# A change to a kernel

A Trainium2 kernel in raw Bass. Each change is traced through the code before it is run; then its result is given, and at the end why.

## The kernel

This version passes the check below. Parts that the changes do not touch are left out, as marked.

~~~python
from contextlib import ExitStack
import numpy as np
import concourse.bass as bass
from concourse import mybir
from concourse.alu_op_type import AluOpType as ALU
ACT = mybir.ActivationFunctionType
F32 = mybir.dt.float32
BF16 = mybir.dt.bfloat16
I32 = mybir.dt.int32
AX = mybir.AxisListType.X
B, N, W = 4, 1024, 128
P = 128
T = N // P
HALF = 512
# ... lines 15 to 28 left out
STACK = DK * 6
PIECES_M = 2
HALVES = 2 * NGRP
UNITS = HALVES * T
MPH = 32
AHEAD = MPH + 6
CATCH_UP = 8
HL, DL, WIN = 8, 64, 64
INNER = HL * DL
# ... lines 38 to 40 left out
KEYS = 2 * WIN
# ... lines 42 to 47 left out
def build(nc, d, out):
    with ExitStack() as ctx:
# ... lines 50 to 53 left out
        PS = ctx.enter_context(nc.psum_tensor("PS", [P, 8, HALF], F32))
        def pair(i):
            return PS[:, i:i + 2, :].rearrange("p a n -> p (a n)")
        res = {}
        for name, shape, dt in RESIDENT:
            res[name] = sb(name, [P] + list(shape), dt)
        ident, upper, ones = res["ident"], res["upper"], res["ones"]
# ... lines 61 to 69 left out
        sc = sb("sc", [P, 16])
# ... lines 71 to 73 left out
        x_in = sb("x_in", [P, T, W])
        xf = sb("xf", [P, T, W])
        s_at = sb("s_at", [P, T, W])
# ... lines 77 to 79 left out
        tmp = sb("tmp", [P, T, W])
        tmp2 = sb("tmp2", [P, T, W])
# ... lines 82 to 91 left out
        used = [0]
        def take(shape, dt=F32, at=None):
            n = int(np.prod(shape))
            words = n if dt == F32 else (n + 1) // 2
            if at is None:
                at = used[0]
                used[0] += words
            assert at + words <= 22272, (shape, at, words)
            v = arena[:, at:at + words]
            if dt == BF16:
                v = v.bitcast(BF16)
            names = " ".join(f"d{i}" for i in range(len(shape)))
            return v.rearrange(f"p ({names}) -> p {names}", **{f"d{i}": s for i, s in enumerate(shape)})
# ... lines 105 to 114 left out
        used[0] = 0
# ... lines 116 to 133 left out
        used[0] = 0
        hs = take([8, HALF])
        ym = take([4, T // 2, W])
        used[0] = l0_end
# ... lines 138 to 152 left out
        used[0] = 0
        QS = take([NGRP, 2, N], BF16)
        KS = take([NGRP, 2, N], BF16)
        vaug = take([T, H1, 32])
        pb_at = used[0]
        pb = take([8, N])
        at = pb_at
        qkf = take([2, N], F32, at); at += 2 * N
        qkr = take([2, N], F32, at); at += 2 * N
        qk3 = take([2, 3, N], BF16, at)
        on = tmp[:].rearrange("p t w -> p (t w)")
        den_t = tmp2[:].rearrange("p t w -> p (t w)")
        o_t = xT[:]
        mxp = take([2, GH, T // 2, 2])
        mneg = take([2, MPH // 2])
# ... lines 168 to 174 stand in the diff
        rq = take([T, 2 * HL])
        rqt = take([T, 2 * HL])
# ... lines 177 to 192 stand in the diff
        names = """out_gone xnT_ps xnT lg clipped ex c3 c3T_ps c3T rs den_ps ab ab3 ab3T_ps ab3T v_ps vsb x_ps cv sm bx_ps bsb ax_ps t1 ub o s_ps s
# ... lines 194 to 200 stand in the diff
        S = {n: sem(n) for n in names}
        go, x_loaded, out_done, xn_tiles = sem("go"), sem("x_loaded"), sem("out_done"), sem("xn_tiles")
        S0 = {n: sem(n) for n in "w_loaded k_loaded one_set one_w dve0 act0 u_ready sn p_ps p_read2".split()}
        def stepper(eng, s):
            n = [0]
            def link(ins):
                n[0] += 1
                ins.then_inc(s, 1)
                eng.wait_ge(s, n[0])
# ... lines 210 to 240 left out
        def bc(v, shape, axis):
            return v.unsqueeze(axis).broadcast_to(shape)
# ... lines 243 to 247 left out
        def _(sp):
# ... lines 249 to 258 left out
            sp.dma_start(x_in[:], d["x"][0].rearrange("(t p) w -> p t w", p=P)).then_inc(x_loaded, 16)
            sp.sem_inc(S["out_gone"], 1)
            with sp.Fori(0, B) as b:
# ... lines 262 to 275 left out
                def load_max(h):
# ... lines 277 to 283 left out
                    rows = scr_m[h % 2].rearrange("i (s r n) -> r i s n", r=2, n=HALF)
                    for r in range(2):
                        sp.dma_start(QS[64 * r + STACK:64 * r + STACK + PIECES_M, g, :, HALF * hq:HALF * hq + HALF],
                                     rows[r]).then_inc(S["m_row"], 16)
# ... lines 288 to 299 left out
                        load_group(2 + h // 2)
                    if h >= 3 and h % 2 == 1:
                        move_out((h - 3) // 2)
                move_out(NGRP - 1)
# ... lines 304 to 326 stand in the diff
                sp.dma_start(ob_, tmp2[:]).then_inc(out_done, 16)
                sp.wait_ge(S["arrive"], ENGINES)
                for n in names:
                    if n not in l0_names:
# ... lines 331 to 336 left out
        def _(pool):
            with pool.Fori(0, B) as b:
# ... lines 339 to 350 left out
                pool.memset(vaug[:, :, :, DK:32], 1.0).then_inc(S["cleared"], 1)
# ... lines 352 to 359 left out
                        pool.tensor_tensor(zz[:, half], src[:, half], ym[:, m % 4], ALU.add).then_inc(S["z"], 1)
                pool.wait_ge(S["xaT_ps"], T)
                pool.tensor_tensor(xa[:], xa[:], bc(res["bo"][:], [P, T, W], 1), ALU.add).then_inc(S["xab"], 1)
# ... lines 363 to 384 stand in the diff
                        pool.wait_ge(S["s1"], 1)
                        pool.tensor_tensor(s1[:], s1[:], bc(res["ln_beta"][:], [P, T, W], 1), ALU.add)\
                            .then_inc(S["s1"], 1)
                    pool.wait_ge(S["xf"], (2 * l + 1) * T)
                    pool.wait_ge(S["hT"], 4 * l + 4)
                    pool.tensor_tensor(tmp2[:], xf[:], bc(res["b2f"][:, l], [P, T, W], 1), ALU.add)\
# ... lines 391 to 393 left out
        def _(act):
            act.wait_ge(S0["dve0"], 1)
            for i in range(2):
                for c in range(CH):
# ... lines 398 to 401 left out
                    act.activation(sinb[:, n % 2], u_a[:, n % 2], ACT.Sin, scale=6.283185).then_inc(S0["sn"], 1)
# ... lines 403 to 408 left out
            act.activation(p2e[:], p2s, ACT.Exp).then_inc(S0["act0"], 1)
            act.wait_ge(S0["act0"], 3)
            with act.Fori(0, B) as b:
                link = stepper(act, S["act_step"])
                for i in range(2):
                    act.wait_ge(S["xnT_ps"], 4 * i + 4)
                    act.copy(xT[:, i * HALF:i * HALF + HALF], PS[:, 6 + i, :]).then_inc(S["xnT"], 1)
                act.wait_ge(S["clipped"], 1)
                act.activation(ex, cl, ACT.Exp).then_inc(S["ex"], 1)
                def move_v(c):
# ... lines 419 to 422 left out
                    act.copy(vsb[:, c % 2], pair(0)).then_inc(S["vsb"], 1)
                for i in range(2):
                    act.wait_ge(S["xrT_ps"], 4 * i + 4)
                    act.activation(xr0T[:, i * HALF:i * HALF + HALF], PS[:, 6 + i, :], ACT.Identity,
                                   scale=res["norm_w"][:, 0:1]).then_inc(S["xrT"], 1)
                act.wait_ge(S["c3T_ps"], 1)
                act.copy(cross3T[0:PCS * H0], PS[0:PCS * H0, 2:4, :].rearrange("p a n -> p (a n)")).then_inc(S["c3T"], 1)
                move_v(0)
                act.wait_ge(S["ab3T_ps"], 1)
                act.copy(AB3T, pair(4)).then_inc(S["ab3T"], 1)
                act.wait_ge(S["bx_ps"], 1)
                act.copy(bsb[:, 0], pair(6)).then_inc(S["bsb"], 1)
                move_v(1)
                move_v(2)
                for c in range(1, CH):
# ... lines 438 to 440 left out
                    act.copy(bsb[:, c % 2], pair(4)).then_inc(S["bsb"], 1)
# ... lines 442 to 444 left out
                act.activation(re, re, ACT.Exp).then_inc(S["rt_ex"], 1)
                for k in range(2 * LOOPS):
                    for e in range(E):
                        if k in (1, 2) and e == 3:
                            hf = (k + 1) % 2
                            act.wait_ge(S["xrT_ps"], 8 + 4 * k)
                            act.activation(xT[:, HALF * hf:HALF * hf + HALF], PS[:, up_bank("xT", k + 1, 0), :],
                                           ACT.Identity, scale=res["norm_w"][:, 0:1]).then_inc(S["xrT"], 1)
# ... lines 453 to 463 left out
                        if k in (1, 2) and e == 5:
                            half = slice(T // 2 * ((k + 1) % 2), T // 2 * ((k + 1) % 2) + T // 2)
                            act.wait_ge(S["rt_in"], k + 1)
                            act.activation(re[:, half], re[:, half], ACT.Exp).then_inc(S["rt_ex"], 1)
                        if k == 3 and e == 3:
                            act.wait_ge(S["z"], 3 * E)
                            act.activation(tmp[:, 0:T // 2], zz[:, 0:T // 2], ACT.Silu).then_inc(S["g0"], 1)
                act.wait_ge(S["z"], 4 * E)
                act.activation(tmp[:, T // 2:T], zz[:, T // 2:T], ACT.Silu).then_inc(S["g0"], 1)
                for i in range(2):
                    act.wait_ge(S["xaT_ps"], 4 * i + 4)
                    act.copy(xT[:, i * HALF:i * HALF + HALF], PS[:, i, :]).then_inc(S["xaT"], 1)
                for qk in range(2):
                    act.wait_ge(S["q_ps" if qk == 0 else "k_ps"], 1)
                    if qk == 0:
                        act.activation(qkf[:, 0], pair(2), ACT.Identity, bias=bqc, scale=cq).then_inc(S["qkf"], 1)
                    else:
                        act.activation(qkf[:, 1], pair(4), ACT.Identity, bias=res["bk"][:, 0:1]).then_inc(S["qkf"], 1)
                for qk in range(2):
                    act.wait_ge(S["qkf"], qk + 1)
                    act.copy(qk3[:, qk, 0], qkf[:, qk]).then_inc(S["bf1"], 1)
                for qk in range(2):
                    act.wait_ge(S["r1"], qk + 1)
                    act.copy(qk3[:, qk, 1], qkr[:, qk]).then_inc(S["bf2"], 1)
# ... lines 488 to 495 left out
                for n in range(2 * UNITS + 3):
                    if n < 2 * UNITS:
# ... lines 498 to 500 left out
                        act.activation(pb[:, n % 8], pair(2 * (n % 2)), ACT.Exp).then_inc(S["p"], 1)
                    if n >= 16 and n % 16 == 2:
# ... lines 503 to 507 left out
                        act.copy(on[:, HALF * hq:HALF * hq + HALF], PS[:, 4, :]).then_inc(S["on"], 1)
                for l in range(DEPTH):
                    for i in range(2):
                        act.wait_ge(S["hT_ps"], 16 * l + 4 * i + 4)
# ... lines 512 to 562 stand in the diff
                                       bias=res["ln_b"][:, l:l + 1], scale=res["ln_g"][:, l:l + 1])\
                            .then_inc(S["hT"], 1)
                    for i, (c, m) in enumerate(HC):
# ... lines 566 to 569 left out
                        act.activation(gl[0:m, n % 2], PS[0:m, 3:5, :].rearrange("p a n -> p (a n)"), ACT.Gelu,
                                       bias=res["b1g"][0:m, l * 3 + i:l * 3 + i + 1]).then_inc(S["gl"], 1)
                act.wait_ge(S["xf"], 2 * T * DEPTH)
                act.activation(tmp[:], xf[:], ACT.Silu).then_inc(S["gfin"], 1)
                meet(act, b)
        @block.vector
        def _(dve):
            dve.memset(one_f, 1.0).then_inc(S0["one_set"], 1)
            dve.memset(sc[:], 0.0).then_inc(S0["dve0"], 1)
# ... lines 579 to 581 left out
            dve.wait_ge(S0["one_w"], 16 * H1)
            k0 = [1]
            def link(ins):
# ... lines 585 to 590 stand in the diff
            pa = res["pos_ab"]
            link(dve.tensor_scalar(pa[:], pa[:], 1.0 / TWO_PI, None, ALU.mult))
            for i in range(2):
# ... lines 594 to 603 left out
            link(dve.tensor_scalar(sc[:, 5:6], rby[:, 2:3], PM, 1.0, ALU.mult, ALU.add))
# ... lines 605 to 671 left out
            with dve.Fori(0, B) as b:
# ... lines 673 to 711 left out
                    link(dve.tensor_tensor(c2, c2, bc(res["before"][:], sq4, 1), ALU.mult))
# ... lines 713 to 828 left out
                for qk in range(2):
                    dve.wait_ge(S["bf1"], qk + 1)
                    dve.tensor_tensor(qkr[:, qk], qkf[:, qk], qk3[:, qk, 0], ALU.subtract).then_inc(S["r1"], 1)
                for i in range(2):
                    dve.wait_ge(S["v1_ps"], 1)
                    dve.wait_ge(S["cleared"], 1)
# ... lines 835 to 838 left out
                for qk in range(2):
                    dve.wait_ge(S["bf2"], qk + 1)
                    dve.tensor_tensor(qk3[:, qk, 2], qkr[:, qk], qk3[:, qk, 1], ALU.subtract).then_inc(S["bf3"], 1)
                def max_rows(h):
                    rows = slice(0, MPH // 2)
# ... lines 844 to 866 left out
                def shifted_half(l):
                    dve.memset(hT[64:P, 0:1], 0.0).then_inc(S["hT_late"], 1)
                    for i in range(2):
                        dve.wait_ge(S["hT_ps"], 16 * l + 4 * i + 4)
                        n = HALF - i
                        dve.tensor_copy(hT[64:P, HALF * i + 1:HALF * i + 1 + n], PS[64:P, 1 + i, 0:n])\
                            .then_inc(S["hT_late"], 1)
                shifted_half(0)
                dve.wait_ge(S["on_moved"], 128 * NGRP)
                link(dve.reciprocal(den_t, den_t))
# ... lines 877 to 879 left out
                link(dve.tensor_tensor(tmp.rearrange("p t w -> p (t w)"), pair(6), xa.rearrange("p t w -> p (t w)"),
                                       ALU.add))
                layer_norm(tmp, s1, epsr, "x2")
                dve.wait_ge(S["x2"], T)
                for l in range(DEPTH):
                    xs = xn2 if l == 0 else xf
                    if l:
# ... lines 887 to 900 stand in the diff
                            o = qk_b[u % 2].rearrange("p (q h f c) -> p q h f c", q=2, h=HL, f=2)[:, :, :, hf]
                            v = qk_ps.rearrange("p (q h f c) -> p q h f c", q=2, h=HL, f=2)[:, :, :, 1 - hf]
# ... lines 903 to 927 stand in the diff
                    def late_stats(t):
                        if t < T - 1:
                            dve.wait_ge(S["hsh"], 32 * (l * (T - 1) + t + 1))
                            dve.wait_ge(S["hcp_v"], (T + 1) * l + t + 1)
# ... lines 932 to 969 stand in the diff
                    dve.tensor_copy(tmp[:, T - 1, 64:W], PS[:, 7, W:W + 64]).then_inc(S["hcp_v"], 1)
                    link(late_stats(T - 1))
                    norm_scales(None, 1e-5)
                    norm_apply(tmp, s_at, S["ffn_tile"])
                    if l == DEPTH - 1:
                        dve.wait_ge(x_loaded, b * 16 + 32)
                        dve.wait_ge(S["ffn_tile"], T * DEPTH)
                        norm_scales(x_in, 1e-5)
                    for i, (c, m) in enumerate(HC):
# ... lines 979 to 987 left out
                    for i in range(2):
# ... lines 989 to 991 left out
                        dve.tensor_tensor(o, v, PS[:, 7 if i == 0 else 0, :], ALU.add).then_inc(S["xf"], T // 2)
                    dve.wait_ge(S["xf"], 2 * T * (l + 1))
# ... lines 994 to 996 left out
                dve.tensor_tensor(tmp2[:], tmp[:], x1[:], ALU.add).then_inc(S["obuf"], 1)
                meet(dve, b)
        @block.tensor
        def _(pe):
            def mm(o, w, v, start=True, stop=True, **kw):
                return pe.matmul(o, w, v, start=start, stop=stop, **kw)
# ... lines 1003 to 1018 left out
            with pe.Fori(0, B) as b:
# ... lines 1020 to 1045 left out
                mm(PS[:, 5, 0:T * H0], ones[:], rsum, start=False).then_inc(S["den_ps"], 1)
# ... lines 1047 to 1118 left out
                for k in range(2 * LOOPS):
                    if k >= 2:
                        pe.wait_ge(S["xrT"], k + 1)
                    for e in range(E):
                        if k in (1, 2) and e == 3:
                            up_free(up_at["xT", k + 1, 0])
                            hf = (k + 1) % 2
                            for t in range(T // 2):
                                pe.wait_ge(S["xr"], 4 + 4 * k + t + 1)
                                pe.transpose(PS[:, up_bank("xT", k + 1, 0), P * t:P * t + P],
                                             tmp2[:, T // 2 * hf + t], ident[:]).then_inc(S["xrT_ps"], 1)
# ... lines 1130 to 1162 left out
                def maxima(lo, hi):
                    for m in range(lo, min(hi, MPH * HALVES), 2):
# ... lines 1165 to 1172 left out
                        for r in range(2):
                            rows = slice(64 * r, 64 * r + STACK)
# ... lines 1175 to 1186 left out
                for n in range(2 * UNITS + 3):
                    if n < 2 * UNITS:
# ... lines 1189 to 1196 left out
                        for r in range(2):
                            rows = slice(64 * r, 64 * r + STACK + PIECES_M)
# ... lines 1199 to 1217 left out
                def out_products():
                    pe.wait_ge(S["otn"], 1)
                    for t in range(T):
                        ins = mm(PS[:, 6 + t // 4, W * (t % 4):W * (t % 4) + W], o_t[:, P * t:P * t + P], res["wo1"][:])
                    ins.then_inc(S["op_ps"], 1)
                for l in range(DEPTH):
                    xs = xn2 if l == 0 else xf
                    if l:
                        pe.wait_ge(S["xf"], 2 * T * l)
                    else:
                        pe.wait_ge(S["xn2"], T)
                    transposes(xs, 1, None, "hT_ps")
                    pe.wait_ge(S["hT"], 4 * l + 2)
                    pe.wait_ge(S["hT_late"], 3 * l + 3)
                    if l == 0:
# ... lines 1233 to 1262 stand in the diff
                        for c in range(4):
                            for b2 in range(2):
# ... lines 1265 to 1324 stand in the diff
                    transposes(s_at, 1, "ffn_tile", "hT_ps", base=T * l)
                    pe.wait_ge(S["hT"], 4 * l + 4)
                    def second(k):
                        pe.wait_ge(S["hg"], 3 * l + k + 1)
                        c, m = HC[k]
                        for t in range(T):
                            ins = mm(PS[:, 7 if t < 4 else 0, W * (t % 4):W * (t % 4) + W], hg[0:m, k, P * t:P * t + P],
# ... lines 1332 to 1335 left out
                    for i, (c, m) in enumerate(HC):
# ... lines 1337 to 1398 left out
def layouts(i):
    f = np.float32
    def rows(v):
# ... lines 1402 to 1442 left out
def kernel(**inputs):
# ... lines 1444 to 1452 left out
    d["scr_m"] = nc.dram_tensor("scr_m", (2, PIECES_M, GH * HALF), BF16, kind="Internal").ap()
# ... lines 1454 to 1457 left out
~~~

## The check

Each version is built for the chip and then run in the instruction-level simulator with its race detector on. The run must end, and the outputs must be finite and agree with the reference within bounds. A version can fail by a data race, a semaphore race, a deadlock, NaN or inf, wrong values, a read of memory that it has not written, or a refusal by the build. The simulator fills memory that was never written with NaN and refuses most reads of bytes that still belong to an earlier tile. The race detector takes semaphore waits and drains, with what follows from them, as order. Queue order serves between TensorE's matmuls and transposes, except in the row-tile case below; on another engine it does not order a compute instruction's write after an earlier compute instruction's read, whatever the distance. It also counts as data races, when nothing orders them, two engines on one PSUM bank and 32-partition quadrant, reads included; two matmuls from different row tiles of one tiling mode into one bank and quadrant; and two Pool instructions in which different Q7 cores both read or both write the same 16 partitions, the cores being counted from each operand's start partition. A wait on an engine's compute instruction covers its earlier compute instructions. Most reads of SBUF or PSUM bytes last written under another tensor's name are refused, padding included.

## Change 1, to the kernel above

~~~diff
--- before.py
+++ after.py
@@ -168,7 +168,7 @@
         msp = take([2, PIECES_M, P], BF16)
         used[0] = 0
         kT = take([4, WIN + N])
-        qT = take([4, N])
+        qT = take([2, 4, P])
         vl = take([T, INNER])
         vz = take([T, INNER])
         ssq = take([T, 2 * HL])
@@ -177,16 +177,13 @@
         ml = take([2, 2, 4])
         sl = take([3, 2, 4])
         rl = take([3, 2, 4])
-        after = used[0]
-        pl = take([3, 2, 4, KEYS])
+        pl = take([2, 2, 4, KEYS])
         pt = take([2, 2, 4, P])
+        hT = take([N])
+        qk_a = [take([2 * INNER]) for _ in range(2)]
+        qk_sq = take([2 * INNER])
         olT = x_in[:].rearrange("p (q c) n -> p q c n", c=4)
-        part = [take([2 * INNER], F32, after + i * 2 * INNER) for i in range(4)]
-        hT = take([N], F32, after + 4 * 2 * INNER)
-        flat = [v[:].rearrange("p t w -> p (t w)") for v in (tmp, x_in, s_at, tmp2)]
-        qk_a = part[0:2] + flat[0:2]
-        qk_b = flat[2:4]
-        qk_sq = part[2:4]
+        qk_b = [v[:].rearrange("p t w -> p (t w)") for v in (s_at, tmp2)]
         used[0] = 4 * (WIN + N)
         gl = take([2, N])
         hg = take([3, N])
@@ -194,7 +191,7 @@
         xr xrT_ps xrT rt rt_read rt_in rt_ex up_ps hs y ym z g0 xn2
         xa xaT_ps xaT q_ps k_ps v1_ps qkf bf1 r1 bf2 bf3 vaug scr_w qs_loaded0 qs_loaded1 qs_loaded2 qs_loaded3 mx_ps mx mneg mT_ps msp m_scr m_row
         st_ps p pv on on_moved otn xab op_ps x2 s1
-        sh_ps hsh hcp_v hT_ps hT hT_late qkv_ps sq rotb rqe qkr kq_ps kq vl s_lps ml p_exp pn ssq ssq_ok rq0 rot vz ptd pt_ps pt o_lps olT ol_ps xf
+        sh_ps hsh hcp_v hT_ps hT hT_late qk_ps qkv_ps sq rotb rqe qkr kq_ps kq vl s_lps ml p_exp pn ssq ssq_ok rq0 rot vz0 vz1 vz2 vz3 vz4 vz5 vz6 vz7 ptd pt_ps pt o_lps olT ol_ps xf
         ffn_tile g_ps a_ps gl hg y2_ps xb gfin obuf
         cleared dve_step act_step arrive""".split()
         l0_names = names[1:names.index("xn2")]
@@ -304,23 +301,24 @@
                 for n in l0_names:
                     sp.sem_clear(S[n])
                 for l in range(DEPTH):
-                    for t in range(T):
-                        sp.wait_ge(S["vl"], l * T + t + 1)
-                        if l == 0 and t == 0:
-                            sp.wait_ge(S["cleared"], 3)
-                        sp.dma_start(vz[64:P, t], vl[0:64, t]).then_inc(S["vz"], 16)
-                        if t < T - 1:
-                            sp.dma_start(vz[0:64, t + 1], vl[64:P, t]).then_inc(S["vz"], 16)
-                    for t in range(T - 1):
-                        n = l * (T - 1) + t
-                        sp.wait_ge(S["xf"], 2 * T * l + t + 1)
-                        if n:
-                            sp.wait_ge(S["hsh"], 32 * n)
-                        sp.dma_start(tmp[1:P, t, 64:W], xf[0:P - 1, t, 64:W]).then_inc(S["hsh"], 16)
-                        if t == 0:
-                            sp.dma_start(tmp[0:1, t, 64:W], d["zero"]).then_inc(S["hsh"], 16)
-                        else:
-                            sp.dma_start(tmp[0:1, t, 64:W], xf[P - 1:P, t - 1, 64:W]).then_inc(S["hsh"], 16)
+                    for j in range(-3, T + 4):
+                        t = j + 3
+                        if 0 <= t < T:
+                            sp.wait_ge(S["vl"], l * T + t + 1)
+                            sp.dma_start(vz[64:P, t], vl[0:64, t]).then_inc(S["vz%d" % t], 16)
+                            if t < T - 1:
+                                sp.dma_start(vz[0:64, t + 1], vl[64:P, t]).then_inc(S["vz%d" % (t + 1)], 16)
+                        t = j - 4
+                        if 0 <= t < T - 1:
+                            n = l * (T - 1) + t
+                            sp.wait_ge(S["xf"], 2 * T * l + t + 1)
+                            if n:
+                                sp.wait_ge(S["hsh"], 32 * n)
+                            sp.dma_start(tmp[1:P, t, 64:W], xf[0:P - 1, t, 64:W]).then_inc(S["hsh"], 16)
+                            if t == 0:
+                                sp.dma_start(tmp[0:1, t, 64:W], d["zero"]).then_inc(S["hsh"], 16)
+                            else:
+                                sp.dma_start(tmp[0:1, t, 64:W], xf[P - 1:P, t - 1, 64:W]).then_inc(S["hsh"], 16)
                 sp.wait_ge(S["xf"], (2 * DEPTH - 1) * T)
                 sp.dma_start(x_in[:], x_next).then_inc(x_loaded, 16)
                 sp.wait_ge(S["obuf"], 1)
@@ -363,22 +361,23 @@
                 pool.wait_ge(S["on"], HALVES)
                 pool.memset(kT[:, :, 0:WIN], 0.0).then_inc(S["cleared"], 1)
                 pool.wait_ge(S["cleared"], 2)
-                pool.memset(vz[64:P, 0], 0.0).then_inc(S["cleared"], 1)
+                pool.memset(vz[0:64, 0], 0.0).then_inc(S["cleared"], 1)
                 pool.wait_ge(S["cleared"], 3)
                 for l in range(DEPTH):
-                    for t in range(T + 2):
-                        u = l * T + t
-                        if t < T:
-                            v = qk_a[u % 4]
+                    for j in range(-3, T):
+                        t, u = j + 2, l * T + j + 2
+                        if 0 <= t < T:
+                            pool.wait_ge(S["ssq_ok"], u + 1)
+                            pool.tensor_tensor(rq[:, t], ssq[:, t], sc[:, 11:12].broadcast_to([P, 2 * HL]), ALU.pow).then_inc(S["rq0"], 1)
+                            pool.wait_ge(S["rot"], u + 1)
+                            pool.wait_ge(S["rqe"], u + 1)
+                            v = qk_a[u % 2][:, INNER:].rearrange("p (h c) -> p h c", c=DL)
+                            pool.tensor_tensor(v, v, bc(rq[:, t, HL:], [P, HL, DL], 2), ALU.mult).then_inc(S["qkr"], 1)
+                        t, u = j + 3, l * T + j + 3
+                        if 0 <= t < T:
+                            v = qk_a[u % 2]
                             pool.wait_ge(S["rotb"], u + 1)
                             pool.tensor_tensor(v, v, qk_b[u % 2], ALU.add).then_inc(S["rot"], 1)
-                        if t >= 2:
-                            k = u - 2
-                            pool.wait_ge(S["rot"], k + 1)
-                            pool.wait_ge(S["rqe"], k + 1)
-                            v = qk_a[k % 4][:, INNER:].rearrange("p (h c) -> p h c", c=DL)
-                            pool.tensor_tensor(v, v, bc(rq[:, t - 2, HL:], [P, HL, DL], 2), ALU.mult)\
-                                .then_inc(S["qkr"], 1)
                     if l == 0:
                         pool.wait_ge(S["x2"], T)
                         pool.tensor_tensor(s1[:], s1[:], bc(gam[:], [P, T, W], 1), ALU.mult).then_inc(S["s1"], 1)
@@ -512,51 +511,53 @@
                         act.copy(hT[0:64, i * HALF:i * HALF + HALF], PS[0:64, 1 + i, :]).then_inc(S["hT"], 1)
                     if l == 0:
                         act.wait_ge(S["cleared"], 3)
-                    for t in range(T + 4):
-                        u = l * T + t
-                        if t >= 4:
-                            k, tt = u - 4, t - 4
-                            act.wait_ge(S["kq_ps"], 2 * k + 1)
-                            act.copy(qT[:, :, P * tt:P * tt + P], PS[:, 6, :].rearrange("p (c n) -> p c n", c=4))\
-                                .then_inc(S["kq"], 1)
-                            act.wait_ge(S["kq_ps"], 2 * k + 2)
-                            act.copy(kT[:, :, WIN + P * tt:WIN + P * tt + P],
-                                     PS[:, 7, :].rearrange("p (c n) -> p c n", c=4)).then_inc(S["kq"], 1)
-                        if t < T:
+                    def exps(t):
+                        n = l * T + t
+                        act.wait_ge(S["ml"], n + 1)
+                        if n >= 2:
+                            act.wait_ge(S["pt_ps"], 2 * (n - 1))
+                        for r in range(2):
+                            for c in range(4):
+                                h = 2 * c + r
+                                act.activation(pl[:, n % 2, r, c], PS[:, r, KEYS * c:KEYS * c + KEYS],
+                                               ACT.Exp, bias=ml[:, n % 2, r, c:c + 1], scale=rq[:, t, h:h + 1],
+                                               accum_out=sl[:, n % 3, r, c:c + 1]).then_inc(S["p_exp"], 1)
+                    for j in range(-3, T + 3):
+                        if 0 <= j < T:
+                            exps(j)
+                        t, u = j - 3, l * T + j - 3
+                        if 0 <= t < T:
+                            act.wait_ge(S["o_lps"], u + 1)
+                            if u >= 2:
+                                act.wait_ge(S["ol_ps"], u - 1)
+                            act.copy(olT[:, u % 2], PS[:, 7, :].rearrange("p (c n) -> p c n", c=4)).then_inc(S["olT"], 1)
+                        t, u = j - 2, l * T + j - 2
+                        if 0 <= t < T:
+                            if u >= 2:
+                                act.wait_ge(S["o_lps"], u - 1)
+                            for r in range(2):
+                                act.wait_ge(S["pt_ps"], 2 * u + r + 1)
+                                act.copy(pt[:, u % 2, r], PS[:, 5 + r, :].rearrange("p (c n) -> p c n", c=4))\
+                                    .then_inc(S["ptd" if r else "pt"], 1)
+                        t, u = j + 3, l * T + j + 3
+                        if 0 <= t < T:
+                            act.wait_ge(S["qkv_ps"], u + 1)
+                            act.copy(vl[:, t], PS[:, 4, :]).then_inc(S["vl"], 1)
+                        t, u = j + 2, l * T + j + 2
+                        if 0 <= t < T:
+                            act.wait_ge(S["kq_ps"], 2 * u + 1)
+                            if t >= 2:
+                                act.wait_ge(S["s_lps"], u - 1)
+                            act.copy(qT[:, t % 2], PS[:, 5, :].rearrange("p (c n) -> p c n", c=4)).then_inc(S["kq"], 1)
+                            act.wait_ge(S["kq_ps"], 2 * u + 2)
+                            act.copy(kT[:, :, WIN + P * t:WIN + P * t + P],
+                                     PS[:, 6, :].rearrange("p (c n) -> p c n", c=4)).then_inc(S["kq"], 1)
+                        t, u = j + 3, l * T + j + 3
+                        if 0 <= t < T:
                             act.wait_ge(S["rotb"], u + 1)
-                            if u >= 2:
-                                act.wait_ge(S["ssq"], u - 1)
-                            act.activation(qk_sq[u % 2], pair(2 * (t % 2)), ACT.Square).then_inc(S["sq"], 1)
-                            act.copy(vl[:, t], PS[:, 4 + t % 2, :]).then_inc(S["vl"], 1)
-                        if 2 <= t <= T and t % 2 == 0:
-                            k = t - 2
-                            act.wait_ge(S["ssq_ok"], u // 2)
-                            act.activation(rqt[:, k:k + 2], ssq[:, k:k + 2], ACT.Sqrt).then_inc(S["rq0"], 1)
-                    for u in range(T + 4):
-                        n = T * l + u
-                        if u < T:
-                            act.wait_ge(S["ml"], n + 1)
-                            if n >= 3:
-                                act.wait_ge(S["pt_ps"], 2 * (n - 2))
-                            for r in range(2):
-                                for c in range(4):
-                                    h = 2 * c + r
-                                    act.activation(pl[:, n % 3, r, c], PS[:, 2 * (n % 2) + r, KEYS * c:KEYS * c + KEYS],
-                                                   ACT.Exp, bias=ml[:, n % 2, r, c:c + 1], scale=rq[:, u, h:h + 1],
-                                                   accum_out=sl[:, n % 3, r, c:c + 1]).then_inc(S["p_exp"], 1)
-                        if 2 <= u <= T + 1:
-                            m = n - 2
-                            if m >= 2:
-                                act.wait_ge(S["o_lps"], m - 1)
-                            act.wait_ge(S["pt_ps"], 2 * m + 1)
-                            act.copy(pt[:, m % 2, 0], PS[:, 4, :].rearrange("p (c n) -> p c n", c=4)).then_inc(S["pt"], 1)
-                        if 3 <= u <= T + 2:
-                            q = n - 3
-                            act.wait_ge(S["o_lps"], q + 1)
-                            if q >= 2:
-                                act.wait_ge(S["ol_ps"], q - 1)
-                            act.copy(olT[:, q % 2], PS[:, 6, :].rearrange("p (c n) -> p c n", c=4))\
-                                .then_inc(S["olT"], 1)
+                            if u >= 1:
+                                act.wait_ge(S["ssq"], u)
+                            act.activation(qk_sq, pair(2), ACT.Square).then_inc(S["sq"], 1)
                     for i in range(2):
                         act.wait_ge(S["hT_ps"], 16 * l + 8 + 4 * i + 4)
                         act.activation(xT[:, i * HALF:i * HALF + HALF], PS[:, 1 + i, :], ACT.Identity,
@@ -585,6 +586,7 @@
                 k0[0] += 1
                 ins.then_inc(S0["dve0"], 1)
                 dve.wait_ge(S0["dve0"], k0[0])
+            link(dve.memset(sc[:, 11:12], -0.5))
             link(dve.tensor_copy(identb[:], ident[:]))
             link(dve.tensor_copy(band[:], band_f))
             link(dve.tensor_copy(pick[:].rearrange("p (h a) -> p h a", a=A0), bc(res["pick"][:], [P, H0, A0], 2)))
@@ -887,14 +889,13 @@
                         shifted_half(l)
                     def rotate(t):
                         u = l * T + t
-                        dve.wait_ge(S["qkv_ps"], u + 1)
-                        if u >= 4:
-                            dve.wait_ge(S["kq_ps"], 2 * u - 6)
+                        dve.wait_ge(S["qk_ps"], u + 1)
                         if u >= 2:
+                            dve.wait_ge(S["kq_ps"], 2 * u - 2)
                             dve.wait_ge(S["rot"], u - 1)
-                        qk_ps = pair(2 * (t % 2))
+                        qk_ps = pair(2)
                         shape = [P, 2, HL, DL]
-                        dve.tensor_tensor(qk_a[u % 4].rearrange("p (q h c) -> p q h c", q=2, c=DL),
+                        dve.tensor_tensor(qk_a[u % 2].rearrange("p (q h c) -> p q h c", q=2, c=DL),
                                           qk_ps.rearrange("p (q h c) -> p q h c", q=2, c=DL),
                                           bc(rot_c[:, l, t], shape, 2), ALU.mult)
                         for hf in range(2):
@@ -903,25 +904,34 @@
                             w = rot_s[:, l, t].rearrange("p q (f c) -> p q f c", f=2)[:, :, hf]
                             ins = dve.tensor_tensor(o, v, bc(w, [P, 2, HL, DL // 2], 2), ALU.mult)
                         ins.then_inc(S["rotb"], 1)
-                    for t in range(T + 1):
+                    def norms(t):
                         u = l * T + t
-                        if t < T:
-                            rotate(t)
-                        if t >= 1:
-                            k = t - 1
-                            dve.wait_ge(S["sq"], u)
-                            dve.tensor_reduce(ssq[:, k], qk_sq[(u - 1) % 2].rearrange("p (h c) -> p h c", c=DL),
-                                              AX, ALU.add).then_inc(S["ssq"], 1)
-                        if 2 <= t and t % 2 == 0:
-                            k = t - 2
-                            y, v, w = rq[:, k:k + 2], ssq[:, k:k + 2], rqt[:, k:k + 2]
-                            dve.wait_ge(S["ssq"], u)
-                            dve.tensor_scalar(v, v, 1e-24, None, ALU.max).then_inc(S["ssq_ok"], 1)
-                            dve.wait_ge(S["rq0"], u // 2)
-                            link(dve.reciprocal(y, w))
-                            link(dve.scalar_tensor_tensor(w, y, -0.5, y, ALU.mult, ALU.mult))
-                            link(dve.tensor_tensor(w, w, v, ALU.mult))
-                            dve.scalar_tensor_tensor(y, w, 1.5, y, ALU.add, ALU.mult).then_inc(S["rqe"], 2)
+                        y, v, w = rq[:, t], ssq[:, t], rqt[:, t]
+                        dve.wait_ge(S["sq"], u + 1)
+                        dve.tensor_reduce(v, qk_sq.rearrange("p (h c) -> p h c", c=DL), AX, ALU.add).then_inc(S["ssq"], 1)
+                        dve.wait_ge(S["ssq"], u + 1)
+                        dve.tensor_scalar(v, v, 1e-24, None, ALU.max).then_inc(S["ssq_ok"], 1)
+                        dve.wait_ge(S["rq0"], u + 1)
+                        link(dve.scalar_tensor_tensor(w, y, -0.5, y, ALU.mult, ALU.mult))
+                        link(dve.tensor_tensor(w, w, v, ALU.mult))
+                        dve.scalar_tensor_tensor(y, w, 1.5, y, ALU.add, ALU.mult).then_inc(S["rqe"], 1)
+                    def divide(t):
+                        m = l * T + t
+                        dve.wait_ge(S["p_exp"], 8 * (m + 1))
+                        link(dve.reciprocal(rl[:, m % 3], sl[:, m % 3]))
+                        v = pl[:, m % 2]
+                        dve.tensor_tensor(v, v, bc(rl[:, m % 3], [P, 2, 4, KEYS], 3), ALU.mult).then_inc(S["pn"], 1)
+                    def maximum(t):
+                        n = l * T + t
+                        sv = PS[:, 0:2, :].rearrange("p r (c k) -> p r c k", k=KEYS)
+                        dve.wait_ge(S["s_lps"], n + 1)
+                        if n >= 2:
+                            dve.wait_ge(S["p_exp"], 8 * (n - 1))
+                        dve.wait_ge(S["rqe"], n + 1)
+                        link(dve.tensor_reduce(ml[:, n % 2], sv, AX, ALU.max))
+                        dve.scalar_tensor_tensor(ml[:, n % 2], ml[:, n % 2], -1.0,
+                                                 rq[:, t, 0:HL].rearrange("p (c r) -> p r c", r=2),
+                                                 ALU.mult, ALU.mult).then_inc(S["ml"], 1)
                     def own_half(t):
                         dve.wait_ge(S["xf"], 2 * T * l + t + 1)
                         dve.tensor_copy(tmp[:, t, 0:64], xf[:, t, 0:64]).then_inc(S["hcp_v"], 1)
@@ -932,38 +942,23 @@
                         else:
                             dve.wait_ge(S["hcp_v"], (T + 1) * (l + 1))
                         return dve.bn_stats(st6[:, t], tmp[:, t])
-                    for u in range(T + 6):
-                        n = T * l + u
-                        if 2 <= u <= T + 1:
-                            m = n - 2
-                            dve.wait_ge(S["p_exp"], 8 * (m + 1))
-                            link(dve.reciprocal(rl[:, m % 3], sl[:, m % 3]))
-                            v = pl[:, m % 3]
-                            dve.tensor_tensor(v, v, bc(rl[:, m % 3], [P, 2, 4, KEYS], 3), ALU.mult).then_inc(S["pn"], 1)
-                        if u < T:
-                            sv = PS[:, 2 * (n % 2):2 * (n % 2) + 2, :].rearrange("p r (c k) -> p r c k", k=KEYS)
-                            dve.wait_ge(S["s_lps"], n + 1)
-                            if n >= 2:
-                                dve.wait_ge(S["p_exp"], 8 * (n - 1))
-                            link(dve.tensor_reduce(ml[:, n % 2], sv, AX, ALU.max))
-                            dve.scalar_tensor_tensor(ml[:, n % 2], ml[:, n % 2], -1.0,
-                                                     rq[:, u, 0:HL].rearrange("p (c r) -> p r c", r=2),
-                                                     ALU.mult, ALU.mult).then_inc(S["ml"], 1)
-                        if u >= 6:
-                            t = u - 6
+                    for j in range(-3, T + 4):
+                        t = j - 4
+                        if 0 <= t < T:
                             dve.wait_ge(S["ol_ps"], l * T + t + 1)
                             dve.tensor_tensor(xf[:, t], xs[:, t], PS[:, 7, 0:W], ALU.add).then_inc(S["xf"], 1)
                             if t:
                                 own_half(t - 1)
                             if t >= 2:
                                 late_stats(t - 2)
-                        if 3 <= u <= T + 2:
-                            m = n - 3
-                            if m >= 2:
-                                dve.wait_ge(S["o_lps"], m - 1)
-                            dve.wait_ge(S["pt_ps"], 2 * m + 2)
-                            dve.tensor_copy(pt[:, m % 2, 1], PS[:, 5, :].rearrange("p (c n) -> p c n", c=4))\
-                                .then_inc(S["ptd"], 1)
+                        if 0 <= j + 2 < T:
+                            norms(j + 2)
+                        if 0 <= j - 1 < T:
+                            divide(j - 1)
+                        if 0 <= j + 3 < T:
+                            rotate(j + 3)
+                        if 0 <= j + 1 < T:
+                            maximum(j + 1)
                     own_half(T - 1)
                     late_stats(T - 2)
                     dve.wait_ge(S["sh_ps"], l + 1)
@@ -1233,30 +1228,37 @@
                         pe.wait_ge(S["on"], HALVES)
                     def qkv(t):
                         u = l * T + t
-                        if t >= 2:
-                            pe.wait_ge(S["vl"], u - 1)
                         w = res["wqkv"][:, l]
-                        for i, bank in enumerate((2 * (t % 2), 2 * (t % 2) + 1, 4 + t % 2)):
+                        for i, bank in enumerate((2, 3, 4)):
+                            if t and i == 0:
+                                pe.wait_ge(S["rotb"], u)
+                                pe.wait_ge(S["sq"], u)
+                            if t and i == 2:
+                                pe.wait_ge(S["vl"], u)
                             ins = mm(PS[:, bank, :], hT[:, P * t:P * t + P], w[:, HALF * i:HALF * i + HALF])
-                        ins.then_inc(S["qkv_ps"], 1)
+                            if i:
+                                ins.then_inc(S["qk_ps" if i == 1 else "qkv_ps"], 1)
                     def kq(t):
                         u = l * T + t
                         for i in range(2):
                             pe.wait_ge(S["qkr" if i else "rot"], u + 1)
-                            if u:
+                            if t >= 4:
+                                pe.wait_ge(S["ptd" if i else "pt"], u - 3)
+                            elif t:
                                 pe.wait_ge(S["kq"], 2 * u - 1 + i)
                             for c in range(4):
-                                ins = pe.transpose(PS[:, 6 + i, P * c:P * c + P],
-                                                   qk_a[u % 4][:, HALF * i + P * c:HALF * i + P * c + P], ident[:])
+                                ins = pe.transpose(PS[:, 5 + i, P * c:P * c + P],
+                                                   qk_a[u % 2][:, HALF * i + P * c:HALF * i + P * c + P], ident[:])
                             ins.then_inc(S["kq_ps"], 1)
                     def scores(t):
                         n = T * l + t
-                        if n >= 2:
-                            pe.wait_ge(S["p_exp"], 8 * (n - 1))
+                        pe.wait_ge(S["kq"], 2 * (n + 1))
+                        if t:
+                            pe.wait_ge(S["p_exp"], 8 * n)
                         for r in range(2):
                             for b2 in range(2):
                                 first = 0 if t == 0 and b2 == 0 else 1
-                                mm(PS[64 * b2:64 * b2 + 64, 2 * (n % 2) + r, :].rearrange("p (c k) -> p c k", k=KEYS),
+                                mm(PS[64 * b2:64 * b2 + 64, r, :].rearrange("p (c k) -> p c k", k=KEYS),
                                    identb[64 * r:64 * r + 64, 64 * r:64 * r + 64],
                                    bc(band[64 * r:64 * r + 64, first], [64, 4, KEYS], 1), stop=False,
                                    tile_position=(64 * r, 64 * b2))
@@ -1265,60 +1267,59 @@
                                 for r in range(2):
                                     rows = slice(64 * r, 64 * r + 64)
                                     w = P * t + WIN * b2
-                                    ins = mm(PS[64 * b2:64 * b2 + 64, 2 * (n % 2) + r, KEYS * c:KEYS * c + KEYS],
-                                             qT[rows, c, w:w + WIN], kT[rows, c, w:w + KEYS], start=False,
+                                    ins = mm(PS[64 * b2:64 * b2 + 64, r, KEYS * c:KEYS * c + KEYS],
+                                             qT[rows, t % 2, c, WIN * b2:WIN * b2 + WIN], kT[rows, c, w:w + KEYS], start=False,
                                              stop=(c == 3), tile_position=(64 * r, 64 * b2))
                         ins.then_inc(S["s_lps"], 1)
-                    for t in range(T + 3):
-                        if t < T:
-                            qkv(t)
-                        if l == 0 and t == 1:
+                    def outputs(t):
+                        m = l * T + t
+                        pe.wait_ge(S["pt"], m + 1)
+                        pe.wait_ge(S["ptd"], m + 1)
+                        pe.wait_ge(S["vz%d" % t], 16 * (2 if t else 1) * (l + 1))
+                        if t:
+                            pe.wait_ge(S["xf"], 2 * T * l + t)
+                        for c in range(4):
+                            for b2 in range(2):
+                                for r in range(2):
+                                    h = 2 * c + r
+                                    ins = mm(PS[64 * r:64 * r + 64, 7, P * c + 64 * b2:P * c + 64 * b2 + 64],
+                                             (vl if b2 else vz)[:, t, DL * h:DL * h + DL],
+                                             pt[:, m % 2, r, c, 64 * b2:64 * b2 + 64], tile_position=(0, 64 * r))
+                        ins.then_inc(S["o_lps"], 1)
+                    def turn(t):
+                        m = l * T + t
+                        pe.wait_ge(S["pn"], m + 1)
+                        for r in range(2):
+                            if t + 3 < T:
+                                pe.wait_ge(S["kq"], 2 * (m + 3) + r + 1)
+                            else:
+                                pe.wait_ge(S["ptd" if r else "pt"], m)
+                            for c in range(4):
+                                ins = pe.transpose(PS[:, 5 + r, P * c:P * c + P], pl[:, m % 2, r, c], ident[:])
+                            ins.then_inc(S["pt_ps"], 1)
+                    def project(t):
+                        q = l * T + t
+                        pe.wait_ge(S["olT"], q + 1)
+                        for c in range(4):
+                            ins = mm(PS[:, 7, 0:W], olT[:, q % 2, c], res["wol"][:, l, c], start=(c == 0), stop=(c == 3))
+                        ins.then_inc(S["ol_ps"], 1)
+                    for j in range(-3, T + 3):
+                        if 0 <= j + 3 < T:
+                            qkv(j + 3)
+                        if l == 0 and j == -3:
                             out_products()
-                        if t == 2 and l == 0:
+                        if 0 <= j - 3 < T:
+                            outputs(j - 3)
+                        if 0 <= j + 1 < T:
+                            scores(j + 1)
+                        if l == 0 and j == -2:
                             pe.wait_ge(S["x2"], T)
-                        if t >= 3:
-                            kq(t - 3)
-                    pe.wait_ge(S["kq"], 2 * T * (l + 1))
-                    scores(0)
-                    for u in range(T + 4):
-                        n = T * l + u
-                        if u + 1 < T:
-                            scores(u + 1)
-                        if 3 <= u <= T + 2:
-                            m = n - 3
-                            t = u - 3
-                            pe.wait_ge(S["pt"], m + 1)
-                            pe.wait_ge(S["ptd"], m + 1)
-                            if t == 0:
-                                pe.wait_ge(S["vz"], 16 * (2 * T - 1) * (l + 1))
-                            if m:
-                                pe.wait_ge(S["olT"], m)
-                            for c in range(4):
-                                for b2 in range(2):
-                                    for r in range(2):
-                                        h = 2 * c + r
-                                        ins = mm(PS[64 * r:64 * r + 64, 6, P * c + 64 * b2:P * c + 64 * b2 + 64],
-                                                 (vl if b2 else vz)[:, t, DL * h:DL * h + DL],
-                                                 pt[:, m % 2, r, c, 64 * b2:64 * b2 + 64], tile_position=(0, 64 * r))
-                            ins.then_inc(S["o_lps"], 1)
-                        if 2 <= u <= T + 1:
-                            m = n - 2
-                            pe.wait_ge(S["pn"], m + 1)
-                            for r in range(2):
-                                if m:
-                                    pe.wait_ge(S["ptd" if r else "pt"], m)
-                                for c in range(4):
-                                    ins = pe.transpose(PS[:, 4 + r, P * c:P * c + P], pl[:, m % 3, r, c], ident[:])
-                                ins.then_inc(S["pt_ps"], 1)
-                        if 4 <= u <= T + 3:
-                            t = u - 4
-                            q = l * T + t
-                            pe.wait_ge(S["olT"], q + 1)
-                            pe.wait_ge(S["xf"], 2 * T * l + t)
-                            for c in range(4):
-                                ins = mm(PS[:, 7, 0:W], olT[:, q % 2, c], res["wol"][:, l, c],
-                                         start=(c == 0), stop=(c == 3))
-                            ins.then_inc(S["ol_ps"], 1)
+                        if 0 <= j + 2 < T:
+                            kq(j + 2)
+                        if 0 <= j - 3 < T:
+                            project(j - 3)
+                        if 0 <= j - 1 < T:
+                            turn(j - 1)
                     pe.wait_ge(S["xf"], (2 * l + 1) * T)
                     mm(PS[:, 7, W:W + 64], shift[:], xf[:, T - 1, 64:W], stop=False)
                     mm(PS[:, 7, W:W + 64], shift_in[:], xf[:, T - 2, 64:W], start=False).then_inc(S["sh_ps"], 1)
~~~

### Trace

1. Hunks in order.
- Arena: qT becomes `[2, 4, P]`, pl two slots. hT, two qk_a and one qk_sq are taken in sequence instead of at fixed offsets from `after`; qk_b is s_at and tmp2.
- Names: `qk_ps` and `vz0..vz7` are added, `vz` goes.
- SP: vz and hsh DMAs are interleaved, with one semaphore per vz tile; the wait on `cleared` >= 3 goes.
- Pool: the memset moves to `vz[0:64, 0]`; a `pow` of ssq into rq is added; rq multiply and rot add are reordered.
- ACT: one pipeline over j; Sqrt goes; banks 0, 1 (scores), 2 to 4 (qkv), 5 and 6 (kq and pt), 7 (outputs).
- DVE: a memset of `sc[:, 11:12]`; norms, divide, rotate and maximum run in one loop.
- PE: qkv, scores, kq, outputs, turn and project run in one loop.

2. Space, in words. kT 4·1088 = 4352; qT 1024 → 5376; vl 4096 → 9472; vz 4096 → 13568; ssq, rq, rqt 128 each → 13952; ml 16, sl 24, rl 24 → 14016; pl 2048 → 16064; pt 2048 → 18112; hT 1024 → 19136; qk_a 2048 → 21184; qk_sq 1024 → 22208. The assert allows 22272, so 64 words (256 bytes) per partition remain. gl and hg start at 4352 and end at 4352 + 2048 + 3072 = 9472, exactly the start of vz. It fits.

3. What lay under the new hT (18112 to 19136) in the first attention? QS and KS are `[NGRP, 2, N]` in BF16. The four `qs_loaded` names suggest NGRP = 4. Rows `64 * r + STACK + PIECES_M` with STACK = 6·DK must stay within 64, so DK <= 10; W = 128 then gives DK = 8 and 16 heads, four per group, again NGRP = 4. QS is 4096 words, KS 4096, vaug 8·16·32 = 4096. Hence pb_at = 12288, and `pb = take([8, N])` runs to 20480. mxp (GH is not printed; 64 words if 4), mneg 32 and msp 256 follow, ending near 20832.
The old hT was at after + 4096, with after = 4352 + 3·4096 + 384 + 64 = 17088, hence 21184 to 22208: above all of that. The new hT starts at 18112 − 12288 = 5824 = 5·1024 + 704, in pb slot 5, column 704, and runs into slot 6.

4. Who writes hT first, and after which wait? ACT's copies follow `act.wait_ge(S["hT_ps"], 16 * l + 4 * i + 4)`. The transposes behind that count are issued by PE after its whole first-attention loop, and a wait on an engine's compute instruction covers its earlier compute instructions, so those copies come after every PE read of pb. DVE's tensor_copy in `shifted_half` has the same wait.
The memset does not: `dve.memset(hT[64:P, 0:1], 0.0).then_inc(S["hT_late"], 1)` stands before the loop holding the wait. `shifted_half(0)` is called after the max_rows section and before `dve.wait_ge(S["on_moved"], 128 * NGRP)`.

5. Is DVE by then ordered after the last users of slot 5? ACT writes `pb[:, n % 8]` for n up to 127, so slot 5 is written at n = 5, 13, ..., 117, 125 on all 128 partitions and 1024 columns. PE then reads it for the products. DVE's share of that phase is reduction of the maxima that PE computes AHEAD = MPH + 6 = 38 ahead of use, and max_rows. The maxima of the last half thus come before the last exps, and need to, since those exps use them. Nothing printed between that work and the memset waits on `p`, `pv`, `on` or `hT_ps`. Lines 844 to 866 are left out; they hold the body of max_rows and its calls, and a wait there cannot be excluded.
On the printed lines the memset at word 18112, partitions 64 to 127, is unordered against ACT's write at n = 125 and PE's read of it. The later `on_moved` wait comes after the memset and cannot order it. The old address did not meet pb, so the old order needed no wait.

6. The vz zeroing. `vz[0:64, 0]` is the half that no DMA writes; `vz[64:P, 0]` is filled by the t = 0 DMA. Does PE see the memset? ACT waits `cleared` >= 3 before its vl copies, SP waits `vl`, and PE waits `vz0`. That chain closes it. Counts: tile 0 gets 16 per layer, the others 32, matching `16 * (2 if t else 1) * (l + 1)`.

7. Start of the pipeline. j = −3: PE qkv(0), then out_products; DVE rotate(0) on `qk_ps` 1; ACT vl(0), and Square(0) on rotb 1; Pool rot(0). j = −2: PE qkv(1) waits rotb 1, sq 1, vl 1, then kq(0) waits rot 1 and qkr 1; DVE norms(0) gives ssq_ok 1; Pool pow, then after rqe 1 the multiply; ACT copies kq(0), then Square(1) on ssq 1. j = −1: PE qkv(2), scores(0) on kq 2, kq(1); DVE norms(1), rotate(2) with kq_ps >= 2, maximum(0) on s_lps 1. No circle appears.

8. Slot reuse, middle trip u = 4. rotate(4) writes qk_a[0] after kq_ps 6, the completed transposes of unit 2, and qk_b after rot 3. kq(4) writes banks 5 and 6 after pt and ptd >= 1, the evacuation of turn(0), the last user of those banks. exps(4) writes pl slot 0 after pt_ps 6, the transposes of unit 2. qT slot 0 waits s_lps 3, scores(2). All are covered.

9. Bank 7, last trips. outputs(7) waits xf 2T·l + 7, DVE's read of project(6); project(7) waits olT 8, ACT's evacuation. turn(5) and later use `ptd`/`pt` >= m in place of the kq count. These hold. The rq chain is ordered as well: pow → rq0 → Newton → rqe → multiply. The Trainium skill does not say whether Pool takes `pow` in tensor_tensor, so that stays a small build risk.

10. Weighing. The loop's counters close. The open fault is hT's new address inside pb, with an unguarded DVE memset while the first attention may still exponentiate into and multiply from slot 5. Corrupted values could result too, but the detector would meet the unordered accesses first. Only an unseen wait in the left-out DVE lines would save it. Forecast: a data race on the arena.

Verdict before the run: it fails with a data race (chance of passing: 17 in 100).

### Result

The version passed the check. It also gave the right result on a Trainium2 chip.

## Why change 1 passed

A near version failed with a data race:

~~~text
PsumBankConflict: PSUM bank conflict (core 0): DVE READ(PS) and the earlier Activation READ(PS) both use PSUM bank 2, partitions 0-31, and nothing orders them: the earlier instruction is Activation instruction #268 and engine DVE is only synchronized with Activation instructions through #267.
Prior Instruction I-1476 : ACT Activation wait:S[qk_ps]>=1 out=[dt.float32@arena_set+21184:[[22272, 128], [1, 1024]]] in=[dt.float32@PS_set+1024:[[4096, 128], [1, 1024]], 0, 1, 0] func=ActivationFunctionType.Square  update:S[sq]++1
[cut]
~~~

From that version to this one (the hunks that bear on the fault; 4 others are left out):

~~~diff
--- before.py
+++ after.py
@@ -540,8 +542,4 @@
                         t, u = j + 3, l * T + j + 3
                         if 0 <= t < T:
-                            act.wait_ge(S["qk_ps"], u + 1)
-                            if u >= 1:
-                                act.wait_ge(S["ssq"], u)
-                            act.activation(qk_sq, pair(2), ACT.Square).then_inc(S["sq"], 1)
                             act.wait_ge(S["qkv_ps"], u + 1)
                             act.copy(vl[:, t], PS[:, 4, :]).then_inc(S["vl"], 1)
@@ -555,4 +553,10 @@
                             act.copy(kT[:, :, WIN + P * t:WIN + P * t + P],
                                      PS[:, 6, :].rearrange("p (c n) -> p c n", c=4)).then_inc(S["kq"], 1)
+                        t, u = j + 3, l * T + j + 3
+                        if 0 <= t < T:
+                            act.wait_ge(S["rotb"], u + 1)
+                            if u >= 1:
+                                act.wait_ge(S["ssq"], u)
+                            act.activation(qk_sq, pair(2), ACT.Square).then_inc(S["sq"], 1)
                     for i in range(2):
                         act.wait_ge(S["hT_ps"], 16 * l + 8 + 4 * i + 4)
~~~

The riskiest place is PSUM banks 2 and 3, now the only pair for q and k. Both DVE's `rotate` and ACT's `Square` read `pair(2)`. The checker counts two engines on one bank and quadrant as a race, reads included; the Trainium skill's PSUM page says such reads collide on the chip too.

The line that keeps them apart is `act.wait_ge(S["rotb"], u + 1)`. `rotb` is raised by the last DVE multiply of `rotate`, so `Square` starts after it. The other direction holds through PE: before rewriting bank 2, `qkv` waits `rotb` and `sq` at `u`, and `rotate` waits `S["qk_ps"]` at `u + 1`. DVE's next read therefore follows the earlier `Square`.

The near version had `act.wait_ge(S["qk_ps"], u + 1)` instead. Its message names Activation I-1476, waiting `S[qk_ps]>=1`, against a DVE read of bank 2. The DVE side is likely `rotate(0)`; both readers were then released by the same PE increment. This version moves `Square` to the end of ACT's trip and waits `rotb`. The original kernel had the same `rotb` wait, over alternating pairs.

The trace in hindsight. Step 5 went wrong. It made a race of `dve.memset(hT[64:P, 0:1], 0.0)` against `pb`, from the absence of a printed wait. The address sum agrees with the near message, which puts `qk_sq` at arena+21184, and the overlap with `pb` is likely. Yet the run reports no race there, so if the two overlap, some order exists. The printed lines do not show which, and they supported an open question, not a forecast of 17. Step 10 carried the same supposed fault into its forecast of a data race on the arena, and that is false too.

No step tested bank 2 for two readers. Step 7 mentions `Square(0) on rotb 1` in passing, and step 8 checks SBUF slots and banks 5 and 6 only. `act.wait_ge(S["rotb"], u + 1)`, with `pe.wait_ge(S["rotb"], u)` and `pe.wait_ge(S["sq"], u)`, shows the pair closed. The counts recounted in steps 2, 6, 8 and 9 hold. Step 9's doubt about `pow` on Pool is settled by the build and both runs.

To carry over. When a PSUM bank pair goes from alternating to single, check every two engines that use it, reads against reads too, for a wait in both directions. An order that only unprinted lines could give stays an open question.
